# A change to a kernel

A Trainium2 kernel in Tile. Each change is traced through the code before it is run; then its result is given, and at the end why.

## The kernel

This version passes the check below. Parts that the changes do not touch are left out, as marked.

~~~python
from contextlib import ExitStack
import concourse.bass as bass
import concourse.tile as tile
from concourse import mybir
F32 = mybir.dt.float32
F32R = mybir.dt.float32r
BF16 = mybir.dt.bfloat16
I32 = mybir.dt.int32
AF = mybir.ActivationFunctionType
OP = mybir.AluOpType
AX = mybir.AxisListType
ET = mybir.EngineType
ds = bass.ds
PSUM = bass.MemoryType.PSUM
DRAM = bass.MemoryType.DRAM
P = 128
S = 14
D = 256
H = 4
F = 64
ZW = H * (F + 1)
# ... lines 22 to 26 left out
SLOPE = 0.01
NEG = -1000.0
BIG = 1e30
# ... lines 30 to 40 stand in the diff
    return bass.AP(tensor=ap.tensor, offset=ap.offset + offset, ap=dims)
def group_starts(nsub):
    return list(range(0, nsub, S)) + [nsub]
def gnn(ctx, tc, io, N, E):
    nc = tc.nc
    NSUB = -(-E // P)
    gs = group_starts(NSUB)
    G = len(gs) - 1
    KT = max(1, sum(t >= NSUB - 24 for t in gs[1:-1]))
    GU = NSUB // S
    GB = min(XB_FROM, G)
    NB = -(-N // P)
    NW = (NB + 1) * P
    SP_ = S * P
    def groups(g):
        return range(gs[g], gs[g + 1])
    def rows(t):
        return min(P, E - t * P)
    const = ctx.enter_context(tc.tile_pool(name="const", bufs=1))
    dram = ctx.enter_context(tc.tile_pool(name="dram", bufs=1, space=DRAM))
# ... lines 61 to 65 left out
    dl_tab = dram.tile([NSUB, P], BF16, name="dl_tab")
    nc.scalar.preload_act_table_set("natural_log_exp_and_others")
    src_sb = const.tile([P, NSUB], I32, name="src_sb")
    n0 = gs[1]
# ... lines 70 to 77 stand in the diff
    nc.scalar.dma_start(gf_i, io["gfl"].partition_broadcast(P))
    consts = const.tile([P, 2 * P + 1], F32, name="consts")
    nc.scalar.dma_start(consts, io["consts"])
# ... lines 81 to 96 stand in the diff
    nc.vector.memset(ones3, 1.0)
    gf = const.tile([P, 2 * G], F32, name="gf")
    nc.vector.tensor_copy(gf, gf_i)
    first, last = gf[:, :G], gf[:, G:]
    dloc = const.tile([P, NSUB], F32, name="dloc")
    pen_f = const.tile([P, NSUB + 1], F32, name="pen_f")
    RG = 10
    parts = [(0, 1)] + [(a, min(a + RG, GU)) for a in range(1, GU, RG)]
    parts = [(gs[a], gs[b], first[:, a:b]) for a, b in parts if b <= GU]
    parts += [(gs[g], gs[g + 1], first[:, g:g + 1]) for g in range(GU, G)]
    vio = const.tile([P, 2 * len(parts) + 8], F32, name="vio")
    nc.vector.memset(vio, 0.0)
    def minus_first(out, dst_i, firsts):
        k = firsts.shape[1]
        w = dst_i.shape[1]
        nc.vector.tensor_tensor(out.rearrange("p (g s) -> p g s", g=k), dst_i.rearrange("p (g s) -> p g s", g=k),
                                firsts.unsqueeze(2).to_broadcast([P, k, w // k]), op=OP.subtract)
    def positions(r, pool):
        c0, c1, firsts = parts[r]
        dst_i = pool.tile([P, RG * S], I32, tag="dst_i", name="dst_i")[:, :c1 - c0]
        nc.sync.dma_start(dst_i, io["dst_p"][:, c0:c1])
        yield
        yield
        minus_first(dloc[:, c0:c1], dst_i, firsts)
    def order(r, pool):
        c0, c1, _ = parts[r]
# ... lines 123 to 187 left out
    def tables(psum, wk):
        nc.vector.memset(negs, -BIG)
        nc.vector.tensor_scalar(gout, gf_i[:1, :G], float(N - P), None, op0=OP.min)
        nc.vector.tensor_copy(oidx, fpart[:, G - KT:])
        v0 = 2 * len(parts)
        dg = wk.tile([P, G], F32, tag="hw", name="dg")
        if G > 1:
            nc.vector.tensor_sub(dg[:, :G - 1], first[:, 1:], first[:, :G - 1])
            nc.vector.tensor_scalar(dg[:, :G - 1], dg[:, :G - 1], float(P), None, op0=OP.is_gt)
            nc.vector.tensor_reduce(vio[:, v0:v0 + 1], dg[:, :G - 1], axis=AX.X, op=OP.max)
        if G > KT:
            nc.vector.tensor_scalar(vio[:, v0 + 1:v0 + 2], first[:, G - KT - 1:G - KT], float(N - P), None,
                                    op0=OP.is_gt)
        nc.vector.tensor_scalar(vio[:, v0 + 2:v0 + 3], first[:, G - 1:], float(N - P), None, op0=OP.is_lt)
        nc.vector.tensor_scalar(dg[:, :G], nbs, float(P), None, op0=OP.is_gt)
        nc.vector.tensor_reduce(vio[:, v0 + 3:v0 + 4], dg[:, :G], axis=AX.X, op=OP.max)
        vsum = wk.tile([P, 1], F32, tag="vsum", name="vsum")
        nc.vector.tensor_reduce(vsum, vio, axis=AX.X, op=OP.add)
        nc.sync.dma_start(wc[:, :, :D], io["W_h"].rearrange("(k p) f -> p k f", p=P))
        att = wk.tile([P, 2, D], F32, tag="tt", name="att", bufs=1)
        nc.sync.dma_start(att, io["att"].partition_broadcast(P).rearrange("p (a f) -> p a f", a=2))
        yield
        yield
        ws = wk.tile([P, D], F32, tag="ag", name="ws")
        for k in range(2):
            for a in range(2):
                nc.vector.tensor_mul(ws, wc[:, k, :D], att[:, a, :])
                nc.vector.tensor_reduce(wc[:, k, D + a * H:D + (a + 1) * H],
                                        ws.rearrange("p (h f) -> p h f", h=H), axis=AX.X, op=OP.add)
        yield
        ones_m = wk.tile([P, P], F32, tag="mk", name="ones_m")
        nc.vector.memset(ones_m, 1.0 / D)
        nc.vector.memset(wc[:, :, WX - 1:], 1.0 / D)
        pm = psum.tile([P, WX - 1], F32, tag="pt", name="pm")
        for k in range(2):
            nc.tensor.matmul(pm, ones_m, wc[:, k, :WX - 1], start=(k == 0), stop=(k == 1))
        yield
        for k in range(2):
            nc.vector.tensor_sub(wc[:, k, :WX - 1], wc[:, k, :WX - 1], pm)
        pv = psum.tile([1, 1], F32, tag="pt", name="pv")
        nc.tensor.matmul(pv, vsum, ones_m[:, :1], start=True, stop=True)
        yield
        tf = wk.tile([1, 1], F32, tag="vsum", name="tf")
        nc.vector.tensor_scalar(tf, pv, 0.0, None, op0=OP.is_gt)
        nc.vector.tensor_copy(trips, tf)
    def break_columns():
        h = NSUB // 2
        for c0, c1 in ((1, h), (h, NSUB)):
            nc.vector.tensor_tensor(pen_f[:, c0:c1], dloc[:, c0:c1], dloc[:, c0 - 1:c1 - 1], op=OP.not_equal)
            nc.vector.tensor_scalar(pen_f[:, c0:c1], pen_f[:, c0:c1], -BIG, None, op0=OP.mult)
            yield
        nc.vector.memset(pen_f[:, :GU * S].rearrange("p (g s) -> p g s", s=S)[:, :, 0], -BIG)
        for g in range(GU, G):
            nc.vector.memset(pen_f[:, gs[g]:gs[g] + 1], -BIG)
        nc.vector.memset(pen_f[:, NSUB:], -BIG)
    def break_rows(psum, wk):
        gi = wk.tile([P, 2], I32, tag="gi", name="gi", bufs=1)
        nc.vector.memset(gi, -(1 << 20))
        nc.sync.dma_start(gi[:G, :1], io["gfl"][:G].unsqueeze(1))
        if G > 1:
            nc.sync.dma_start(gi[1:G, 1:], io["gfl"][G:2 * G - 1].unsqueeze(1))
        fl = wk.tile([P, 2, G], F32, tag="fl", name="fl", bufs=1)
        whole = dloc[:, :GU * S].rearrange("p (g s) -> p g s", s=S)
        for c, e in ((0, 0), (1, S - 1)):
            nc.vector.tensor_copy(fl[:, c, :GU], whole[:, :, e])
            for g in range(GU, G):
                t = gs[g] if c == 0 else gs[g + 1] - 1
                nc.vector.tensor_copy(fl[:, c, g:g + 1], dloc[:, t:t + 1])
        pr = psum.tile([P, 2, P], F32, tag="pt", name="pr")
        for c in range(2):
            nc.tensor.transpose(pr[:G, c, :], fl[:, c, :], ident)
        yield
        gf2 = wk.tile([P, 2], F32, tag="gf2", name="gf2", bufs=1)
        nc.vector.tensor_copy(gf2, gi)
        fx = wk.tile([P, P + 1], F32, tag="fx", name="fx", bufs=1)
        lx = wk.tile([P, P + 1], F32, tag="lx", name="lx", bufs=1)
        nc.vector.memset(fx[:G, P:], BIG)
        nc.vector.tensor_copy(fx[:G, :P], pr[:G, 0])
        nc.vector.tensor_sub(lx[:G, :1], gf2[:G, 1:], gf2[:G, :1])
        nc.vector.tensor_copy(lx[:G, 1:], pr[:G, 1])
        yield
        pen = wk.tile([P, 3, P + 1], F32, tag="pen", name="pen", bufs=1)
        nc.vector.memset(pen[:G], 0.0)
        nc.vector.tensor_tensor(pen[:G, 0], fx[:G], lx[:G], op=OP.not_equal)
        nc.vector.tensor_tensor(pen[:G, 1, :P], lx[:G, 1:], lx[:G, :P], op=OP.not_equal)
        nc.vector.tensor_tensor(pen[:G, 2, :P], fx[:G, 1:], fx[:G, :P], op=OP.not_equal)
        nc.vector.tensor_scalar(pen[:G], pen[:G], -BIG, None, op0=OP.mult)
        nc.sync.dma_start(pen_tab, pen[:G].rearrange("g a p -> g (a p)"))
    def place_rows(t0, psum, wk):
        w = min(P, NSUB - t0)
# ... lines 278 to 283 stand in the diff
    def rsqrt_steps(out, var, tmp):
        nc.scalar.activation(out, var, AF.Ln, bias=eps_c)
        nc.scalar.activation(out, out, AF.Exp, scale=-0.5)
        yield
        nc.vector.tensor_mul(tmp, out, out)
        yield
        nc.vector.scalar_tensor_tensor(tmp, var, LN_EPS, tmp, op0=OP.add, op1=OP.mult)
        yield
        nc.vector.tensor_scalar(tmp, tmp, -0.5, 1.5, op0=OP.mult, op1=OP.add)
        yield
        nc.vector.tensor_mul(out, out, tmp)
    def weave(*steps):
        todo = list(steps)
        while todo:
            todo = [s_ for s_ in todo if next(s_, True) is None]
    def rsqrt(*args):
        weave(rsqrt_steps(*args))
    def split3(out, v, pool):
        r = pool.tile(list(v.shape), F32, tag="split", name="split_r")
# ... lines 303 to 312 left out
        for _ in finish_steps(o, ag, h, rstd, pool):
            pass
    def finish_steps(o, ag, h, rstd, pool):
# ... lines 316 to 318 left out
        nc.vector.scalar_tensor_tensor(rd, rd, 0.0, rd, op0=OP.is_le, op1=OP.add)
        nc.vector.reciprocal(rd, rd)
        t = pool.tile([P, D], F32, tag="fin", name="fin")
        nc.vector.tensor_tensor(t.rearrange("p (h f) -> p h f", f=F), ag[:, :, :F],
                                rd.unsqueeze(2).to_broadcast([P, H, F]), op=OP.mult)
        yield
        nc.vector.scalar_tensor_tensor(t, h, rstd, t, op0=OP.mult, op1=OP.add)
# ... lines 326 to 331 left out
        next(steps)
        yield
        weave(steps)
        nc.vector.scalar_tensor_tensor(rs[:, 1:], mv[:, :1], -1.0, rs[:, :1], op0=OP.mult, op1=OP.mult)
        nc.scalar.activation(o, t, AF.Identity, bias=rs[:, 1:], scale=rs[:, :1])
# ... lines 337 to 343 stand in the diff
    cs = list(zip(cuts, cuts[1:]))
    stat = stage.enter_context(tc.tile_pool(name="stat", bufs=1))
    def mlp(hw, h2_dst, pool, pps, parts_=(None,)):
        w = len(parts_) * P
        p1 = pps.tile([P, 2, w], F32, tag="pt", name="p1")
        r1 = pool.tile([P, 2, w], F32, tag="r1", name="r1", bufs=1)
        for m in range(2):
# ... lines 351 to 369 stand in the diff
            if part is not None:
                part(p2[:, :, cols_])
    def part_stats(g, pool):
        def part(p2):
            mk = pool.tile([P, P], F32, tag="mk", name="mk")
            nc.vector.tensor_scalar(mk, iota_r, nbs[:, g:g + 1], None, op0=OP.is_lt)
# ... lines 376 to 380 left out
            for m in range(2):
                nc.vector.scalar_tensor_tensor(pm[:, m], mk, g_mean[:, m, g:g + 1], pm[:, m],
                                               op0=OP.mult, op1=OP.subtract)
                nc.scalar.activation(pm[:, m], pm[:, m], AF.Square, accum_out=g_sq[:, m, g:g + 1])
        return part
    def edge_messages(early, width, src_cols, ea, pool, gp, pe):
        xg = gp.tile([P, 2, D], F32, tag="xg", name="xg")
# ... lines 388 to 391 left out
        pt = pe.tile([P, 2, D], F32, tag="pe", name="pt")
# ... lines 393 to 402 left out
    def merge(m, v, s_, m_, q_, n_, total, d):
# ... lines 404 to 406 left out
        nc.vector.tensor_tensor(d, m_, m.unsqueeze(2).to_broadcast([P, 2, w]), op=OP.subtract)
        nc.vector.tensor_mul(d, d, d)
        nc.vector.tensor_tensor(d, d, n_.unsqueeze(1).to_broadcast([P, 2, w]), op=OP.mult)
        nc.vector.tensor_add(d, d, q_)
        nc.vector.tensor_reduce(v, d, axis=AX.X, op=OP.add)
    def stats_early(pool, wk):
# ... lines 413 to 415 left out
        yield
        if SG > 0:
            rn = pool.tile([P, 1], F32, name="st_rn")
            nc.vector.tensor_reduce(en[:, :1], nbs[:, :SG], axis=AX.X, op=OP.add)
# ... lines 420 to 425 left out
    def stats_of_groups(mv, mp):
        mean, var = mv[:, :, 0], mv[:, :, 1]
        for o, i in ((ST["es"], g_sum), (ST["em"], g_mean), (ST["eq"], g_sq)):
            nc.vector.tensor_copy(o[:, :, SE - G + SG:], i[:, :, SG:])
        merge(mean, var, ST["es"], ST["em"], ST["eq"], ST["en"], 1.0 / N, ST["dif"])
        nc.vector.tensor_scalar(var, var, 1.0 / N, 0.0, op0=OP.mult, op1=OP.max)
# ... lines 432 to 460 stand in the diff
                nc.vector.tensor_add(hw[:, :, 0], hw[:, :, 0], old)
            if g + 1 < G:
                end = nc.values_load(span_i[:1, g:g + 1], engines=[ET.DVE], min_val=0, max_val=P - 1,
                                     skip_runtime_bounds_check_because="the value is clamped")
                new = wk.tile([P, 2], F32, tag="carry", name="carry")
                nc.vector.tensor_scalar(new, pT[:, :, ds(end, 1)].rearrange("p k o -> p (k o)"), keep0[:, g:g + 1],
                                        None, op0=OP.mult)
# ... lines 468 to 474 stand in the diff
            if g < two and g % 2 == 0:
                HW[g + 1] = wk.tile([P, 2, 2 * P], F32, tag="hw", name="hw")
                yield from totals(g, acc, xw, HW[g + 1][:, :, :P])
                return
            hw = HW.pop(g, None)
            if hw is None:
                hw = wk.tile([P, 2, P], F32, tag="hw", name="hw1")
                yield from totals(g, acc, xw, hw)
                both = [g]
# ... lines 484 to 492 stand in the diff
            xw = wk.tile([P, D], F32, tag="xw", name="xw", bufs=3)
            nc.sync.dma_start(xw, io["x"][ds(base, P)])
            return xw
        def first_table():
            b_bc = be_bc.unsqueeze(1).to_broadcast([P, TB, D])
            whole = N // (TB * P) * TB * P
            todo = [(r0, r0 + TB * P, P, TB) for r0 in range(0, whole, TB * P)]
            for r0 in range(whole, N, P):
                todo.append((r0, min(r0 + P, N), min(P, N - r0), 1))
            loaded = []
            wide = pen_f.shape[1] >= TB * D
            for i in range(len(todo) + LEAD):
                if i < len(todo):
                    a0, a1, n, b = todo[i]
                    if wide and i % (LEAD + 1) == 0:
                        xr = pen_f[:, :TB * D].rearrange("p (b d) -> p b d", b=TB)
                    else:
                        xr = gp.tile([P, TB, D], F32, tag="xr", name="xr", bufs=LEAD + (not wide))
                    xr = xr[:n, :b]
                    nc.sync.dma_start(xr, io["x"][a0:a1].rearrange("(p b) d -> p b d", p=n))
                    loaded.append(xr)
                if i >= LEAD:
                    a0, a1, n, b = todo[i - LEAD]
                    xr = loaded.pop(0)
# ... lines 517 to 526 stand in the diff
            for t in range(t0, t1):
# ... lines 528 to 554 stand in the diff
        PT, XG, HL = {}, {}, {}
        def fetch(k):
            g, j0, w = pairs_[k]
            XG[k] = gp.tile([P, 2, D], F32, tag="xg", name="xg")
            for i in range(w):
                t = gs[g] + j0 + i
                nc.gpsimd.indirect_dma_start(
                    out=XG[k][:, i, :], out_offset=None, in_=io["x"] if g < GB else xb_tab,
                    in_offset=bass.IndirectOffsetOnAxis(ap=src_sb[:, t:t + 1], axis=0))
        def features(k):
            g, j0, w = pairs_[k]
            pt = PT[k] = pe.tile([P, 2, D], F32, tag="pe", name="pt")
            if g < GB:
                nc.tensor.matmul(pt[:, :w], ones3, bias3[:, :w], start=True, stop=False)
            for i in range(w):
                nc.tensor.matmul(pt[:, i, :], EA.pop(gs[g] + j0 + i), we_sb, start=not g < GB, stop=(not g < GB or i == w - 1))
        def sums(k):
            g, j0, w = pairs_[k]
            nc.vector.tensor_add(PT[k][:, :w], PT[k][:, :w], XG.pop(k)[:, :w])
        def upper(k):
            g, j0, w = pairs_[k]
            HL[k] = hlp.tile([P, 2, 2, D], F32R, tag="hl", name="hl")
            nc.scalar.activation(HL[k][:, :w, 0], PT[k][:, :w], AF.Relu)
        def lower(k):
            g, j0, w = pairs_[k]
            nc.vector.scalar_tensor_tensor(HL[k][:, :w, 1], PT.pop(k)[:, :w], 0.0, HL[k][:, :w, 0].bitcast(F32),
                                           op0=OP.max, op1=OP.subtract)
        def add_up(k):
            g, j0, w = pairs_[k]
            n = gs[g + 1] - gs[g]
            if j0 == 0:
                ACC[g] = pg.tile([P, 2, D], F32, tag="acc", name="acc")
            hl = HL.pop(k)
            for i in range(w):
                nc.tensor.matmul(ACC[g].rearrange("p a d -> p (a d)"), OH[g][:, j0 + i],
                                 hl[:, i].rearrange("p a d -> p (a d)"), start=(j0 + i == 0), stop=(j0 + i == n - 1))
        K = len(pairs_)
        firsts_ = [k for k in range(K) if pairs_[k][1] == 0]
        lasts_ = [k for k in range(K) if k + 1 == K or pairs_[k + 1][1] == 0]
        TG = max(0, min(G - 3, GB + len(parts) + 2))
        with tc.manual_schedule(engines={ET.DVE, ET.PE, ET.Activation, ET.SP}):
            def run(gen):
                for _ in gen:
# ... lines 598 to 629 stand in the diff
                    if g == GB - 1:
# ... lines 631 to 639 stand in the diff
                    if 1 <= k:
# ... lines 641 to 669 stand in the diff
                    step(rest)
                if g >= GB:
                    step(checks)
                if k < K and g == TG and pairs_[k][1] == 0:
                    while step(side):
# ... lines 675 to 694 stand in the diff
        nc.sync.dma_start(io["h2T"].rearrange("(k p) n -> p k n", p=P), h2T)
    def middle(h2T, stats, ahead=()):
        with ExitStack() as st:
            mp = st.enter_context(tc.tile_pool(name="mp", bufs=1))
            BB = CH // P
            yp = st.enter_context(tc.tile_pool(name="yp", bufs=2))
            zp = st.enter_context(tc.tile_pool(name="zp", bufs=1))
            sm = st.enter_context(tc.tile_pool(name="sm", bufs=3))
            pz = st.enter_context(tc.tile_pool(name="pz", bufs=4, space=PSUM))
# ... lines 704 to 715 left out
            late = [ci for ci, (c0, c1) in enumerate(cs) if not any(a0 <= c0 and c1 <= a1 for a0, a1, _ in ahead)]
# ... lines 717 to 725 left out
            def relus(ci, k):
# ... lines 727 to 729 left out
                nc.scalar.activation(M["hn", ci][:, k, :c1 - c0], h2T[:, k, c0:c1], AF.Relu,
                                     bias=sh[:, k:k + 1], scale=sc[:, k:k + 1])
# ... lines 732 to 749 left out
            def products(ci):
# ... lines 751 to 753 left out
                for b in range((c1 - c0) // P):
                    if b % 2 == 0:
                        qs.append(pz.tile([P, 2, 4 * P], F32, tag="pz", name="q"))
# ... lines 757 to 762 left out
            def tables_out(ci):
# ... lines 764 to 781 left out
                for q, j, n in two:
# ... lines 783 to 786 left out
                    for b in range(n):
                        nc.scalar.activation(zt[:, j + b, :ZW].rearrange("p (h f) -> p h f", f=F + 1)[:, :, :F],
                                             q[:, b, :D].rearrange("p (h f) -> p h f", f=F), AF.Copy,
                                             scale=rr[:, j + b:j + b + 1])
                for z0, z1 in ((c0, min(c1, N // P * P)), (max(c0, N // P * P), min(c1, N))):
                    if z1 > z0:
                        b0, n = (z0 - c0) // P, min(P, z1 - z0)
# ... lines 794 to 805 left out
            with tc.manual_schedule(engines={ET.DVE, ET.PE, ET.Activation, ET.SP}):
# ... lines 807 to 819 left out
                for i in range(nch + 3):
# ... lines 821 to 830 left out
                    next(d, None)
# ... lines 832 to 834 left out
                    if i in late and todo:
                        load(todo.pop(0))
# ... lines 837 to 840 left out
    stage.close()
    with ExitStack() as st:
        one = st.enter_context(tc.tile_pool(name="one2", bufs=1))
        ring = one.tile([P, RING * S, ZR], F32, name="ring")
        ohp = st.enter_context(tc.tile_pool(name="ohp2", bufs=2))
# ... lines 846 to 856 stand in the diff
        for i in range(3):
            d_ = one.tile([H, P + 1], F32, name=f"down{i}")
# ... lines 859 to 861 left out
            downs.append(d_)
            ups.append(u_)
        T = {"slot": 0}
        def size(g):
            return gs[g + 1] - gs[g]
# ... lines 867 to 870 left out
        def gather(g):
            n = size(g)
            slot = T["slot"] if T["slot"] + n <= RING * S else 0
            T["slot"] = slot + n
# ... lines 875 to 879 left out
            T["zg", g] = zg
        def loads(g):
# ... lines 882 to 884 left out
            dlb = ohp.tile([P, SP_], BF16, tag="dlb", name="dlb")
            nc.sync.dma_start(dlb[:, :n * P], dram_view(dl_tab, gs[g] * P, [[0, P], [1, n * P]]))
            edw = wk.tile([P, EW], F32, tag="edw", name="edw", bufs=9)
            nc.sync.dma_start(edw, ed_tab[ds(base, P)])
            T["dlb", g], T["edw", g] = dlb, edw
        def load_pen(g):
# ... lines 891 to 893 left out
            T["pen", g] = pen
        def load_h(g):
            base = nc.values_load(gf_i[:1, g:g + 1], engines=[ET.SP], min_val=0, max_val=N - 1,
                                  skip_runtime_bounds_check_because=IN_RANGE)
            hw = wk.tile([P, 2, P], F32, tag="hw", name="hw2")
            nc.sync.dma_start(hw, hT_tab.rearrange("(k p) n -> p k n", p=P)[:, :, ds(base, P)])
# ... lines 900 to 910 stand in the diff
            nc.scalar.copy(by_head(brk, g), pen_f[:, gs[g]:gs[g + 1]].unsqueeze(1).to_broadcast([P, H, n]))
            nc.scalar.copy(brk[:, H * n:H * n + 1], negs)
# ... lines 913 to 919 stand in the diff
                    yield
                nc.tensor.matmul(pd[:, j].rearrange("p h c -> p (h c)"), ohT[:, j * P:(j + 1) * P],
# ... lines 922 to 934 stand in the diff
            nc.vector.tensor_tensor_scan(out[:, :n], T["brk", g][:, :n], v[:, :n], -BIG, op0=OP.add, op1=OP.max)
        def scan_back(out, v, g):
            n = H * size(g)
            nc.vector.tensor_tensor_scan(out[:, :n][:, ::-1], T["brk", g][:, 1:n + 1][:, ::-1], v[:, :n][:, ::-1],
                                         -BIG, op0=OP.add, op1=OP.max)
        def logits(g):
            n = H * size(g)
            e = wk.tile([P, S * H], F32, tag="e", name="e")
            v = wk.tile([P, S * H], F32, tag="v", name="v")
            nc.vector.tensor_reduce(by_edge(e, g), T.pop(("pd", g))[:, :size(g)], axis=AX.X, op=OP.add)
            nc.vector.tensor_add(by_edge(e, g), by_edge(e, g), T["zg", g][:, :, ZW:])
            nc.vector.scalar_tensor_tensor(e[:, :n], e[:, :n], SLOPE, e[:, :n], op0=OP.mult, op1=OP.max)
            nc.vector.tensor_scalar(v[:, :n], e[:, :n], 0.0, NEG, op0=OP.is_equal, op1=OP.mult)
            nc.vector.tensor_add(v[:, :n], v[:, :n], e[:, :n])
            run = wk.tile([P, S * H], F32, tag="run", name="run")
# ... lines 950 to 956 stand in the diff
        def rows_between(g):
            pen, tr = T.pop(("pen", g)), T.pop(("tr", g))
            down, up = downs[g % 3], ups[g % 3]
            nc.vector.tensor_tensor_scan(down[:, 1:], pen[:, 1, :P], tr[:, 0], down[:, :1], op0=OP.add, op1=OP.max)
            nc.vector.tensor_tensor_scan(up[:, :P][:, ::-1], pen[:, 2, :P][:, ::-1], tr[:, 1][:, ::-1], -BIG,
                                         op0=OP.add, op1=OP.max)
            both = wk.tile([H, 2, P], F32, tag="both", name="both")
            nc.vector.tensor_add(both[:, 0], down[:, :P], pen[:, 0, :P])
# ... lines 965 to 972 stand in the diff
        def maxima(g):
            n, w = H * size(g), size(g)
            top, bk, v = T.pop(("top", g)), T.pop(("bk", g)), T.pop(("v", g))
            ends = by_head(top, g)[:, :, 0:w:w - 1]
            nc.vector.tensor_tensor(ends, ends, bk.rearrange("p c h -> p h c"), op=OP.max)
            run = wk.tile([P, S * H], F32, tag="run2", name="run2")
            scan_on(run, top, g)
# ... lines 980 to 986 stand in the diff
                dm = wk.tile([1, H], F32, tag="dm", name="dm")
                nc.vector.tensor_tensor(dm, bk[:1, 0], by_head(m, g)[:1, :, 0], op=OP.subtract)
                nc.scalar.activation(dm, dm, AF.Exp)
                T["dm", g] = dm
            T.pop(("brk", g))
        def weigh(g, j0, w):
            n = size(g)
            if j0 == 0:
                T["acc", g] = pa.tile([P, H, F + 1], F32, tag="acc", name="acc2")
            y = yp.tile([P, 2, H, F + 1], F32, tag="y", name="y")
            nc.vector.tensor_tensor(
                y[:, :w], T["zg", g][:, j0:j0 + w, :ZW].rearrange("p s (h f) -> p s h f", f=F + 1),
                by_edge(T["ex", g], g)[:, j0:j0 + w].unsqueeze(3).to_broadcast([P, w, H, F + 1]), op=OP.mult)
            for i in range(w):
                nc.tensor.matmul(T["acc", g].rearrange("p h f -> p (h f)"), T["oh", g][:, j0 + i, :],
                                 y[:, i].rearrange("p h f -> p (h f)"), start=(j0 + i == 0), stop=(j0 + i == n - 1))
        def carry(g):
            acc = T["acc", g]
            if g > 0:
                pcs = wk.tile([1, ZW], F32, tag="pcs", name="pcs")
                nc.scalar.copy(pcs, T.pop(("pc", g - 1)))
# ... lines 1008 to 1021 left out
            yield from finish_steps(o, T.pop(("acc", g)), px, T.pop(("edw", g))[:, EW - 1:], wk)
# ... lines 1023 to 1038 left out
        def run(gen):
            for _ in gen:
                pass
        def step(queue):
            while queue:
                if next(queue[0], True) is None:
                    return
                queue.pop(0)
        with tc.manual_schedule(engines={ET.DVE, ET.PE, ET.Activation, ET.SP}):
# ... lines 1048 to 1057 left out
            for i in range(G + 2):
                work = summed(i)
                units = [(g, *u) for g in work for u in pairs(g)]
                hots = [onehots(g) for g in summed(i + 1)]
                outs = [leave(g) for g in summed(i - 1) if ("acc", g) in T]
# ... lines 1063 to 1077 left out
                def some(k, parts=True):
                    for _ in range(min(k, len(units))):
                        weigh(*units.pop(0))
                        if parts:
                            next(parts_, None)
                if i == G - 1 and i > turn + 1:
                    for j in range(len(units)):
                        some(1)
                        if j % 2:
                            step(outs)
                        else:
                            step(hots)
                    while outs or hots:
                        step(outs)
                        step(hots)
                    logits(i)
                    out = [leave(g) for g in work]
                    step(out)
                    step(out)
                    rows_between(i)
                    step(out)
                    continue
# ... lines 1100 to 1106 stand in the diff
                for g in among([i - 1] if i <= turn else []):
                    rows_between(g)
                if i < G:
                    logits(i)
# ... lines 1111 to 1132 stand in the diff
            lo_f = one.tile([P, 1], F32, name="lo_f")
            lo_i = one.tile([P, 1], I32, name="lo_i")
            b_f = one.tile([P, 1], F32, name="b_f")
            nc.vector.memset(b_f, 0.0)
            with tc.For_i(0, NB, 1):
                nc.vector.tensor_scalar(lo_f, b_f, float(N - P), None, op0=OP.min)
                nc.vector.tensor_copy(lo_i, lo_f)
                nc.vector.tensor_scalar(b_f, b_f, float(P), None, op0=OP.add)
                base = nc.values_load(lo_i[:1], engines=[ET.SP, ET.Activation], min_val=0, max_val=N - P,
                                      skip_runtime_bounds_check_because="the value is a minimum with the bound")
                body(lo_f, base)
    def edge_columns(t, lo_f, pool):
# ... lines 1145 to 1148 left out
        dl = pool.tile([P, 1], F32, tag="s_dl", name="s_dl")
        nc.vector.tensor_copy(dl, dc_)
        nc.vector.tensor_sub(dl, dl, lo_f)
        oh = pool.tile([P, P], F32, tag="s_oh", name="s_oh")
        nc.vector.tensor_scalar(oh, iota_r, dl, None, op0=OP.is_equal)
        return sc_, oh
    def slow_first(h2T, lo_f, base):
        with ExitStack() as st:
            pool = st.enter_context(tc.tile_pool(name="sl0", bufs=1))
            pps = st.enter_context(tc.tile_pool(name="sl0p", bufs=1, space=PSUM))
            tot = pool.tile([P, D], F32, name="tot")
            nc.vector.memset(tot, 0.0)
            with tc.For_i(0, NSUB, 1) as t:
                sc_, oh = edge_columns(t, lo_f, pool)
# ... lines 1163 to 1166 left out
                acc = pps.tile([P, D], F32, name="s_acc")
# ... lines 1168 to 1171 left out
            pT = pps.tile([P, 2, P], F32, tag="pt", name="s_pT")
# ... lines 1173 to 1178 left out
    def slow_second(lo_f, base):
        with ExitStack() as st:
            pool = st.enter_context(tc.tile_pool(name="sl1", bufs=1))
            pps = st.enter_context(tc.tile_pool(name="sl1p", bufs=1, space=PSUM))
# ... lines 1183 to 1196 left out
            def logits(t):
                sc_, oh = edge_columns(t, lo_f, pool)
# ... lines 1199 to 1203 left out
                ohT = pool.tile([P, P], BF16, tag="s_ohT", name="s_ohT")
                nc.vector.tensor_scalar(ohT, dbc, fp, None, op0=OP.is_equal)
                pd = pps.tile([P, H, 3], F32, tag="s_pd", name="s_pd")
# ... lines 1207 to 1215 left out
            with tc.For_i(0, NSUB, 1) as t:
                zg, oh, ohT, v = logits(t)
# ... lines 1218 to 1232 left out
            with tc.For_i(0, NSUB, 1) as t:
                zg, oh, ohT, v = logits(t)
                pd = pps.tile([P, H, 3], F32, tag="s_pd", name="s_pdm")
# ... lines 1236 to 1245 left out
                acc = pps.tile([P, ZW], F32, name="s_acc1")
# ... lines 1247 to 1251 left out
    def stats_of_all(h2T):
        def stats(mv, mp):
            cuts = [(c, min(c + 512, N)) for c in range(0, N, 512)]
# ... lines 1255 to 1261 left out
    with tc.For_i(0, redo, 1):
        with tc.tile_pool(name="tab_s", bufs=1) as ts_:
# ... lines 1264 to 1270 left out
def kernel(**inputs):
# ... lines 1272 to 1275 left out
    x, src, dst, ea = a["x"], a["src"], a["dst"], a["edge_attr_128"]
    N, E = x.shape[0], src.shape[0]
    NSUB = -(-E // P)
    starts = group_starts(NSUB)
    EP = NSUB * P
# ... lines 1281 to 1291 left out
    eap = np.zeros((EP, P), ea.dtype)
# ... lines 1293 to 1318 left out
    io = {k[3:]: nc.dram_tensor(k, v.shape, mybir.dt.from_np(v.dtype), kind="ExternalInput").ap()
          for k, v in arrays.items()}
    io["out"] = nc.dram_tensor("out", (N, D), F32, kind="ExternalOutput").ap()
    for k, s in kernel.debug.items():
        io[k] = nc.dram_tensor("out_" + k, s, F32, kind="ExternalOutput").ap()
# ... lines 1324 to 1327 left out
kernel.debug = {}
~~~

## The check

Each version is built for the chip and then run in the instruction-level simulator with its race detector on. The run must end, and the outputs must be finite and agree with the reference within bounds. A version can fail by a data race, a semaphore race, a deadlock, NaN or inf, wrong values, a read of memory that it has not written, or a refusal by the build. The simulator fills memory that was never written with NaN and refuses most reads of bytes that still belong to an earlier tile. Tile gives a tile its slot at its first write; tiles of one tag take their slots in the order in which the code first writes them, while other ready work may be reordered; a deadlock over slots is found when the kernel is built.

## Change 1, to the kernel above

~~~diff
--- before.py
+++ after.py
@@ -30,11 +30,12 @@
 XB_FROM = 8
 TB = 4
 LEAD = 2
+LOOK = 3
 RING = 5
 YB = 8
-SHORT = 9
+SHORT = 7
 XTB = 4
-FIRST = 256
+FIRST = 384
 CH = 512
 IN_RANGE = "the value is an id of a node, which the kinds of inputs bound"
 def dram_view(ap, offset, dims):
@@ -70,8 +71,6 @@
     nc.sync.dma_start(src_sb[:, :n0], io["src_p"][:, :n0])
     we_sb = const.tile([P, D], F32, name="we_sb")
     nc.scalar.dma_start(we_sb, io["W_edge"])
-    be_row = const.tile([1, D], F32, name="be_row")
-    nc.scalar.dma_start(be_row, io["b_edge"])
     be_bc = const.tile([P, D], F32, name="be_bc")
     nc.scalar.dma_start(be_bc, io["b_edge"].rearrange("o d -> (o d)").partition_broadcast(P))
     gf_i = const.tile([P, 2 * G], I32, name="gf_i")
@@ -81,16 +80,17 @@
     ident = consts[:, :P]
     iota_r = consts[:, P:2 * P]
     iota_c = consts[:, 2 * P:2 * P + 1]
-    be3 = const.tile([1, 3, D], BF16, name="be3")
-    br = const.tile([1, D], F32, name="br")
-    nc.vector.tensor_copy(be3[:, 0], be_row)
-    nc.vector.tensor_sub(br, be_row, be3[:, 0])
-    nc.vector.tensor_copy(be3[:, 1], br)
-    nc.vector.tensor_sub(be3[:, 2], br, be3[:, 1])
     bias3 = const.tile([3, 2, D], BF16, name="bias3")
-    for c in range(3):
-        for i in range(2):
-            nc.scalar.dma_start(bias3[c:c + 1, i], be3[:, c])
+    def bias_rows(row):
+        be3 = row[:1, :3 * D // 2].bitcast(BF16).rearrange("p (c d) -> p c d", c=3)
+        br = row[:1, 2 * D:3 * D]
+        nc.vector.tensor_copy(be3[:, 0], be_bc[:1])
+        nc.vector.tensor_sub(br, be_bc[:1], be3[:, 0])
+        nc.vector.tensor_copy(be3[:, 1], br)
+        nc.vector.tensor_sub(be3[:, 2], br, be3[:, 1])
+        for c in range(3):
+            for i in range(2):
+                nc.scalar.dma_start(bias3[c:c + 1, i], be3[:, c])
     nil = const.tile([P, 1, 1], F32, name="nil")
     nc.vector.memset(nil, 0.0)
     ones3 = const.tile([3, P], BF16, name="ones3")
@@ -278,6 +278,7 @@
         pr = psum.tile([P, P], F32, tag="pt", name="pr2")
         nc.tensor.transpose(pr[:w], dloc[:, t0:t0 + w], ident)
         yield
+        yield
         pb = wk.tile([P, P], BF16, tag="pb", name="pb")
         nc.scalar.copy(pb[:w], pr[:w])
         nc.sync.dma_start(dl_tab[t0:t0 + w], pb[:w])
@@ -337,7 +338,7 @@
     stage = ExitStack()
     tab = stage.enter_context(tc.tile_pool(name="tab", bufs=1))
     h2T = tab.tile([P, 2, NW], F32, name="h2T")
-    eap = stage.enter_context(tc.tile_pool(name="eap", bufs=2))
+    eap = stage.enter_context(tc.tile_pool(name="eap", bufs=3))
     cuts = [0] + [min(c0, NB * P) for c0 in range(FIRST, NB * P + CH, CH)]
     if cuts[-1] - cuts[-2] > P:
         cuts.insert(-1, cuts[-1] - P)
@@ -351,19 +352,18 @@
             for k in range(2):
                 nc.tensor.matmul(p1[:, m, :], w1_sb[:, k, m * P:(m + 1) * P], hw[:, k, :w],
                                  start=(k == 0), stop=(k == 1))
-            yield
+            yield 1 if m == 0 else 4
         for m in range(2):
             nc.scalar.activation(r1[:, m, :], p1[:, m, :], AF.Relu, bias=b1_c[:, m:m + 1])
-        yield
         p2 = pps.tile([P, 2, w], F32, tag="pt", name="p2")
         for m in range(2):
             for k in range(2):
                 nc.tensor.matmul(p2[:, m, :], w2_sb[:, k, m * P:(m + 1) * P], r1[:, k, :],
                                  start=(k == 0), stop=(k == 1))
-            yield
+            yield 1 if m == 0 else 4
         for i, part in enumerate(parts_):
             if i:
-                yield
+                yield 1
             cols_ = slice(i * P, (i + 1) * P)
             for m in range(2):
                 nc.scalar.activation(h2_dst(m, i), p2[:, m, cols_], AF.Identity, bias=b2_c[:, m:m + 1])
@@ -432,29 +432,23 @@
         nc.vector.tensor_add(mean, mean, b2_c)
     AHEAD = []
     with ExitStack() as st:
-        gp = st.enter_context(tc.tile_pool(name="gp", bufs=14))
+        gp = st.enter_context(tc.tile_pool(name="gp", bufs=11))
         ldp = st.enter_context(tc.tile_pool(name="ldp", bufs=1))
         wk = st.enter_context(tc.tile_pool(name="wk", bufs=2))
-        hlp = st.enter_context(tc.tile_pool(name="hlp", bufs=4))
-        ohp = st.enter_context(tc.tile_pool(name="ohp", bufs=2))
-        pi = st.enter_context(tc.tile_pool(name="pi", bufs=1, space=PSUM))
-        pe = st.enter_context(tc.tile_pool(name="pe", bufs=4, space=PSUM))
+        hlp = st.enter_context(tc.tile_pool(name="hlp", bufs=6))
+        ohp = st.enter_context(tc.tile_pool(name="ohp", bufs=3))
+        pe = st.enter_context(tc.tile_pool(name="pe", bufs=5, space=PSUM))
         pg = st.enter_context(tc.tile_pool(name="pg", bufs=2, space=PSUM))
         pps = st.enter_context(tc.tile_pool(name="pps", bufs=1, space=PSUM))
-        carried, turned = [None], set()
-        row0 = pi.tile([P, 3 * P], F32, name="row0")
-        iota_p = row0[:, :P]
-        nc.vector.tensor_copy(iota_p, iota_r)
+        carried = [None]
         def totals(g, acc, xw, hw):
             ag = wk.tile([P, D], F32, tag="ag", name="ag")
             nc.vector.scalar_tensor_tensor(ag, xw, opem[:, g:g + 1], acc[:, 1], op0=OP.mult, op1=OP.add)
             nc.vector.tensor_add(ag, ag, acc[:, 0])
-            yield
-            pT = row0[:, P:].rearrange("p (k n) -> p k n", k=2)
+            pT = acc[:, 0].rearrange("p (k n) -> p k n", k=2)
             for k in range(2):
                 nc.tensor.transpose(pT[:, k, :], ag[:, k * P:(k + 1) * P], ident)
-            yield
-            turned.add(g)
+            yield 3
             nc.scalar.copy(hw, pT)
             old = carried[0]
             if old is not None:
@@ -468,7 +462,6 @@
                 if old is not None:
                     nc.vector.scalar_tensor_tensor(new, old, whole0[:, g:g + 1], new, op0=OP.mult, op1=OP.add)
                 carried[0] = new
-            yield
         HW = {}
         def flush(g, acc, xw):
             two = G - G % 2 - 2
@@ -484,9 +477,12 @@
             else:
                 yield from totals(g, acc, xw, hw[:, :, P:])
                 both = [g - 1, g]
+            yield -1
             bases = [nc.values_load(gf_i[:1, q:q + 1], engines=[ET.Activation], min_val=0, max_val=N - 1,
                                     skip_runtime_bounds_check_because=IN_RANGE) for q in both]
             yield from mlp(hw, lambda m, i: h2T[:, m, ds(bases[i], P)], wk, pps, [part_stats(q, wk) for q in both])
+            if len(both) > 1:
+                room[0] = 3
         def window(g):
             base = nc.values_load(gf_i[:1, g:g + 1], engines=[ET.SP], min_val=0,
                                   max_val=N - 1, skip_runtime_bounds_check_because=IN_RANGE)
@@ -517,10 +513,10 @@
                     nc.vector.tensor_tensor(xr, xr, b_bc[:n, :b], op=OP.add)
                     nc.sync.dma_start(xb_tab[a0:a1].rearrange("(p b) d -> p b d", p=n), xr)
                 yield
-        def pieces(m):
-            t0, t1 = gs[2 * m], gs[min(2 * m + 2, G)]
-            ea_t = eap.tile([P, 2 * SP_], F32, tag="ea", name="ea_t")
-            cuts = [0, 2, 8, t1 - t0] if m == 0 else [0, t1 - t0]
+        def pieces(g):
+            t0, t1 = gs[g], gs[g + 1]
+            ea_t = eap.tile([P, SP_], F32, tag="ea", name="ea_t")
+            cuts = [0, 2, 8, t1 - t0] if g == 0 else [0, t1 - t0]
             for c0, c1 in zip(cuts, cuts[1:]):
                 if c1 > c0:
                     nc.sync.dma_start(ea_t[:, c0 * P:c1 * P], io["eaT"][:, (t0 + c0) * P:(t0 + c1) * P])
@@ -528,27 +524,32 @@
                 EA[t] = ea_t[:, (t - t0) * P:(t - t0 + 1) * P]
         def ahead():
             c0 = AHEAD[-1][1] if AHEAD else 0
-            c1 = max([c for c in cuts if c0 <= c <= c0 + SP_], default=c0)
+            c1 = max([c for c in cuts if c0 <= c <= c0 + SP_ // 2], default=c0)
             if c1 > c0:
-                xa = eap.tile([P, 2 * SP_], F32, tag="ea", name="ea_x")
+                xa = eap.tile([P, SP_], F32, tag="ea", name="ea_x")
                 xa = xa[:, :2 * (c1 - c0)].rearrange("p (k n) -> p k n", k=2)
                 nc.sync.dma_start(xa, io["xT"].rearrange("(k p) n -> p k n", p=P)[:, :, c0:c1])
                 AHEAD.append((c0, c1, xa))
         def hot(g):
             n = gs[g + 1] - gs[g]
-            OH[g] = ohp.tile([P, S, P], F32R, tag="oh", name="oh")
+            oh = OH[g] = ohp.tile([P, S, P], F32R, tag="oh", name="oh")
+            if g == 0:
+                nc.vector.tensor_tensor(oh[:, :n], iota_r.unsqueeze(1).to_broadcast([P, n, P]),
+                                        dloc[:, gs[g]:gs[g] + n].unsqueeze(2).to_broadcast([P, n, P]), op=OP.is_equal)
+                return
+            for i in range(n):
+                nc.scalar.activation(oh[:, i], iota_r, AF.Square, bias=dloc[:, gs[g] + i:gs[g] + i + 1], scale=-1.0)
+                if i % 3 == 2:
+                    yield
             h = (n + 1) // 2
             for c0, c1 in ((0, h), (h, n)):
                 if c1 > c0:
-                    dl = dloc[:, gs[g] + c0:gs[g] + c1]
-                    nc.vector.tensor_tensor(OH[g][:, c0:c1], iota_p.unsqueeze(1).to_broadcast([P, c1 - c0, P]),
-                                            dl.unsqueeze(2).to_broadcast([P, c1 - c0, P]), op=OP.is_equal)
+                    nc.scalar.activation(oh[:, c0:c1], oh[:, c0:c1].bitcast(F32), AF.Relu, bias=1.0, scale=-2.0)
                 yield
         def zeros():
             for c0 in range(0, NW, 640):
                 nc.scalar.copy(h2T[:, :, c0:min(c0 + 640, NW)], nil.to_broadcast([P, 2, min(640, NW - c0)]))
-                if c0 % 1280:
-                    yield
+                yield
         pairs_ = [(g, j0, min(2, gs[g + 1] - gs[g] - j0)) for g in range(G) for j0 in range(0, gs[g + 1] - gs[g], 2)]
         EA, OH, ACC, XW = {}, {}, {}, {}
         early = stats_early(stat, wk)
@@ -598,32 +599,44 @@
                     pass
             run(positions(0, ldp))
             pieces(0)
+            bias_rows(gp.tile([P, TB * D], F32, tag="xr", name="row", bufs=LEAD))
             run(hot(0))
             load_rest()
             XW[0] = window(0)
+            if G > 1:
+                pieces(1)
             side = [positions(r, ldp) for r in range(1, len(parts))]
             rest = [first_table()]
             checks = [order(r, ldp) for r in range(len(parts))]
-            hots, flushes, final = iter(()), [], []
+            hots, active, extras, room = iter(()), [], [], [0]
             fill = zeros()
-            extras = [place_rows(t0, pps, wk) for t0 in range(0, NSUB, P)]
-            for f in (0, 1):
-                if f < K:
-                    fetch(f)
-                    features(f)
+            for f in range(min(LOOK, K)):
+                fetch(f)
+                features(f)
             def step(queue):
                 while queue:
                     if next(queue[0], True) is None:
                         return True
                     queue.pop(0)
                 return False
+            def drive(k, hurry):
+                for a in list(active):
+                    if k >= a[0] and (a[2] > 0 or active[0] is a):
+                        a[2] = next(a[1], 0)
+                        if a[2] == 0:
+                            active.remove(a)
+                        else:
+                            a[0] = k + (1 if hurry else abs(a[2]))
+                            if a[2] < 0:
+                                a[2] = -1
             for k in range(K + 2):
                 g = pairs_[min(k, K - 1)][0]
+                hurry = g >= G - 2
                 if k < K and pairs_[k][1] == 0:
                     hots = hot(g + 1) if g + 1 < G else iter(())
-                    if g % 2 == 0 and g + 2 < G:
-                        pieces(g // 2 + 1)
-                    elif g % 2 == 0:
+                    if g + 2 < G:
+                        pieces(g + 2)
+                    else:
                         ahead()
                     if g + 1 < G:
                         XW[g + 1] = window(g + 1)
@@ -631,9 +644,9 @@
                         while step(rest):
                             pass
                 j = k - firsts_[g] if k < K else 99
-                if k + 2 < K:
-                    fetch(k + 2)
-                    features(k + 2)
+                if k + LOOK < K:
+                    fetch(k + LOOK)
+                    features(k + LOOK)
                 if k < K:
                     sums(k)
                     upper(k)
@@ -641,29 +654,27 @@
                         lower(k - 1)
                 elif k == K:
                     lower(k - 1)
-                fresh = k - 2 in lasts_
                 if k >= 2:
                     add_up(k - 2)
                     if k - 2 in lasts_:
-                        run(fill)
                         gg = pairs_[k - 2][0]
-                        flushes.append(flush(gg, ACC.pop(gg), XW.pop(gg)))
-                        if gg == G - 1:
-                            final.append(flushes[-1])
-                        if gg > TG and extras:
-                            flushes.append(extras.pop(0))
+                        active.append([k + (1 if hurry else 4), flush(gg, ACC.pop(gg), XW.pop(gg)), 1])
                 if k == min(2, K - 1):
                     places_rest()
-                if j >= 3:
+                if k == (31 if G > 8 else 1):
+                    run(fill)
+                elif 2 <= k < 31 and k % 3:
+                    next(fill, None)
+                if j >= 1:
                     next(hots, None)
                 if k < K and pairs_[min(k + 1, K - 1)][0] != g:
                     run(hots)
-                if k < 7:
-                    next(fill, None)
-                if k < K and not (fresh and len(flushes) == 1):
-                    step(flushes)
-                    if len(flushes) > 1 or g >= G - 2:
-                        step(flushes)
+                drive(k, hurry)
+                if room[0]:
+                    room[0] -= 1
+                    if extras and next(extras[0], True) is not None:
+                        extras.pop(0)
+                        room[0] = 0
                 if len(side) >= len(parts) - 1 or not rest:
                     step(side)
                 if 2 <= k < K and k % 2 == 0:
@@ -675,20 +686,16 @@
                         pass
                     while step(checks):
                         pass
-                    flushes.append(tables(pps, wk))
-                    extras = [break_columns(), break_rows(pps, wk)] + extras
+                    extras = [tables(pps, wk), break_columns(), break_rows(pps, wk)]
+                    extras += [place_rows(t0, pps, wk) for t0 in range(0, NSUB, P)]
                 if k == K - 1:
                     ahead()
                 if k == max(0, K - 6):
                     run(early)
-            if final and final[0] in flushes:
-                flushes.remove(final[0])
-                while G > 1 and G - 2 not in turned:
-                    step(flushes)
-                for _ in range(3):
-                    next(final[0], None)
-                flushes.append(final[0])
-            for q in (side, rest, checks, flushes, extras):
+            while active:
+                k += 1
+                drive(k, True)
+            for q in (side, rest, checks, extras):
                 while step(q):
                     pass
     if "h2T" in io:
@@ -846,11 +853,10 @@
         wk = st.enter_context(tc.tile_pool(name="wk2", bufs=3))
         yp = st.enter_context(tc.tile_pool(name="yp2", bufs=YB))
         ps = st.enter_context(tc.tile_pool(name="ps2", bufs=1, space=PSUM))
-        pa = st.enter_context(tc.tile_pool(name="pa2", bufs=3, space=PSUM))
-        cst = ps.tile([P, P + 2 * S * H + 4 * H], F32, name="cst")
-        pds = ps.tile([P, 3, S, H, 3], F32, name="pds")
-        iota_p = cst[:, :P]
-        nc.vector.tensor_copy(iota_p, iota_r)
+        pa = st.enter_context(tc.tile_pool(name="pa2", bufs=2, space=PSUM))
+        exs = ps.tile([P, 2, S * H], F32, name="exs")
+        pds = [ps.tile([P, S, H, 3], F32, name=f"pds{i}") for i in range(2)]
+        trbk = ps.tile([P, 2 * P + 4 * H], F32, name="trbk")
         niota = one.tile([P, 1], F32, name="niota")
         nc.vector.tensor_scalar(niota, iota_c, -1.0, None, op0=OP.mult)
         downs, ups = [], []
@@ -900,11 +906,11 @@
             T["hw", g] = hw
         def places(g):
             n = size(g)
-            ohT = ohp.tile([P, SP_], BF16, tag="ohT", name="ohT")
+            ohT = ohp.tile([P, SP_], BF16, tag="ohT", name="ohT", bufs=3)
             nc.scalar.activation(ohT[:, :n * P], T.pop(("dlb", g))[:, :n * P], AF.Square, bias=niota)
             T["ohT", g] = ohT
             yield
-            nc.scalar.activation(ohT[:, :n * P], ohT[:, :n * P], AF.Relu, bias=1.0, scale=-1.0)
+            nc.scalar.activation(ohT[:, :n * P], ohT[:, :n * P], AF.Relu, bias=1.0, scale=-2.0)
         def breaks(g):
             n = size(g)
             brk = wk.tile([P, S * H + 1], F32, tag="brk", name="brk", bufs=5)
@@ -913,7 +919,7 @@
             T["brk", g] = brk
         def dst_parts(g):
             n = size(g)
-            pd = T["pd", g] = pds[:, g % 3]
+            pd = T["pd", g] = pds[g % 2]
             ohT = T.pop(("ohT", g))
             for j in range(n):
                 if j and j % 2 == 0:
@@ -922,13 +928,15 @@
                                  T["edw", g].bitcast(BF16)[:, :3 * H], start=True, stop=True)
         def onehots(g):
             n = size(g)
-            T["oh", g] = ohp.tile([P, S, P], F32, tag="oh", name="oh", bufs=3)
+            oh = T["oh", g] = ohp.tile([P, S, P], F32, tag="oh", name="oh", bufs=3)
+            for i in range(n):
+                nc.scalar.activation(oh[:, i], iota_r, AF.Square, bias=dloc[:, gs[g] + i:gs[g] + i + 1], scale=-1.0)
+                if i % 4 == 3:
+                    yield
             h = (n + 1) // 2
             for c0, c1 in ((0, h), (h, n)):
                 if c1 > c0:
-                    nc.vector.tensor_tensor(
-                        T["oh", g][:, c0:c1], iota_p.unsqueeze(1).to_broadcast([P, c1 - c0, P]),
-                        dloc[:, gs[g] + c0:gs[g] + c1].unsqueeze(2).to_broadcast([P, c1 - c0, P]), op=OP.is_equal)
+                    nc.scalar.activation(oh[:, c0:c1], oh[:, c0:c1], AF.Relu, bias=1.0, scale=-2.0)
                 yield
         def scan_on(out, v, g):
             n = H * size(g)
@@ -950,7 +958,7 @@
             scan_on(run, v, g)
             top = wk.tile([P, S * H], F32, tag="top", name="top")
             scan_back(top, run, g)
-            tr = ps.tile([H, 2, P], F32, tag="tr", name="tr")
+            tr = trbk[:H, :2 * P].rearrange("h (c p) -> h c p", c=2)
             nc.tensor.transpose(tr[:, 0], by_head(top, g)[:, :, size(g) - 1], ident)
             nc.tensor.transpose(tr[:, 1], by_head(top, g)[:, :, 0], ident)
             T["v", g], T["top", g], T["tr", g] = v, top, tr
@@ -965,8 +973,8 @@
             nc.vector.tensor_add(both[:, 1], up[:, 1:], pen[:, 0, 1:])
             if g + 1 < G:
                 nc.scalar.copy(downs[(g + 1) % 3][:, :1], down[:, P:])
-            b0 = P + 2 * S * H + g % 2 * 2 * H
-            bk = cst[:, b0:b0 + 2 * H].rearrange("p (c h) -> p c h", c=2)
+            b0 = 2 * P + g % 2 * 2 * H
+            bk = trbk[:, b0:b0 + 2 * H].rearrange("p (c h) -> p c h", c=2)
             for c in range(2):
                 nc.tensor.transpose(bk[:, c], both[:, c], ident[:H, :H])
             T["bk", g] = bk
@@ -980,7 +988,7 @@
             m = wk.tile([P, S * H], F32, tag="m", name="m")
             scan_back(m, run, g)
             nc.vector.tensor_sub(v[:, :n], v[:, :n], m[:, :n])
-            ex = cst[:, P + (g % 2) * S * H:P + (g % 2 + 1) * S * H]
+            ex = exs[:, g % 2]
             nc.scalar.activation(ex[:, :n], v[:, :n], AF.Exp)
             T["ex", g] = ex
             if g > 0:
@@ -1100,7 +1108,6 @@
                 while out:
                     step(out)
                 step(outs)
-                step(hots)
                 some(1, False)
                 step(spots)
                 step(spots)
@@ -1111,22 +1118,24 @@
                 some(1)
                 step(hots)
                 some(1)
+                step(hots)
                 some(1)
                 step(outs)
+                step(hots)
                 for g in among([i] if i >= turn else []):
                     rows_between(g)
                 some(1)
+                step(hots)
                 step(outs)
                 some(1)
-                step(outs)
                 step(hots)
                 while outs:
                     step(outs)
-                some(len(units))
+                while units or hots:
+                    some(1)
+                    step(hots)
                 for _ in parts_:
                     pass
-                while hots:
-                    step(hots)
     def blocks(body):
         with ExitStack() as st:
             one = st.enter_context(tc.tile_pool(name="slow", bufs=1))
~~~

### Trace

1. The diff, hunk by hunk.
   - Constants: `LOOK = 3`, `SHORT` 7, `FIRST` 384.
   - `be_row`, `be3` and `br` leave the const pool. `bias_rows(row)` works in a `gp` tile of tag `xr`.
   - `place_rows` gains a yield.
   - `eap` goes to 3 tiles of half the size, one per group.
   - `mlp` and `totals` yield numbers. `pT` moves from `row0` into `acc[:, 0]`.
   - Pools: `gp` 11, `hlp` 6, `ohp` 3, `pe` 5; `pi` is removed.
   - `hot(g)` moves to ScalarE, as Square then Relu, for g > 0, and `next(hots, None)` moves from `j >= 3` to `j >= 1`.
   - `flushes` becomes `active`, driven by `drive`, and `room` gates `extras`.
   - Second half: `cst`, `pds` and `tr` become `exs`, two `pds` tiles and `trbk`; `pa` drops to 2; `onehots` moves to ScalarE; the Relu scale becomes -2.0.

2. Does `bias_rows` stay inside its row? `row` is `[P, TB * D]` = 1024 fp32. `:3 * D // 2` is 384 fp32, which is 768 bf16 = 3 x 256. `br` takes columns 512 to 767, so nothing overlaps. `be_bc[:1]` is loaded by an earlier `dma_start`. `be3` columns are written by VectorE before the DMAs read them, and Tile orders those. `bias3` is filled before `features(0)` is traced. Closed.

3. PSUM in the first half: `pe` 5 + `pg` 2 + `pps` 1 = 8 banks, exactly the 8 that the Trainium skill's PSUM page gives. Before it was 1 + 4 + 2 + 1 = 8. `pe` and `acc` tiles are 2 x 256 x 4 = 2048 bytes, one bank. In the second half `exs` (448 bytes), two `pds` (672 each) and `trbk` (272 x 4 = 1088) take 4 banks, and `pa` takes 2. For the tiles that the change touches that is 6, as before (`cst`, `pds`, `tr`, `pa` 3). It fits.

4. `totals` now transposes into `acc[:, 0]`. The reads of `acc[:, 1]` and `acc[:, 0]` into `ag` are traced first, and the transposes read `ag`, so a true dependency puts them after both VectorE reads. The bank then holds `pT` until `nc.scalar.copy(hw, pT)` and the `ds(end, 1)` read. The next `start` into that slot waits for the tile's release. Values stay right.

5. Are the one-hot values right? `Square(-iota + dloc)` is 0 on a match and at least 1 for other integers. `Relu(1 - 2q)` gives 1 and 0. Scale -2.0 only adds margin for a rounded square. The `.bitcast(F32)` view of an F32R tile keeps its shape, and the write is in place on one engine with Tile's waits. The arithmetic holds where `dloc` holds data.

6. Who writes `dloc[:, gs[1]:]` before `hot(1)` reads it? The writer is `minus_first(dloc[:, c0:c1], dst_i, firsts)` in `positions(1, ldp)`, part 1, which starts at group 1. Only `run(positions(0, ldp))` runs before the loop, and it covers columns 0 to 13. The other parts sit in `side`, which is stepped only by `if len(side) >= len(parts) - 1 or not rest: step(side)`, late in each trip, and by the later drain at `TG` and at the end. Trips with G > 1 and seven pairs per group:
   - k = 0: `hots = hot(1)`; j = 0, so no `next`. `step(side)` issues the `dst_i` DMA and stops at the first yield.
   - k = 1: j = 1, so `next(hots, None)` runs. It traces three activations with `bias=dloc[:, gs[1] + i:gs[1] + i + 1]`, columns 14, 15 and 16. Only afterwards does `step(side)` move to the second yield, with no write.
   - k = 2: `next(hots, None)` traces columns 17, 18 and 19. Then `step(side)` finally traces `minus_first` for part 1.
   - k = 3: columns 20 to 22 are read after that write.
   Six columns are therefore read before their write is traced.

7. Can something else order the write first? Tile derives dependencies from traced order, so `minus_first` becomes a write after that read and waits for it; the read waits for nothing in those columns. The block is inside `tc.manual_schedule` for VectorE and ScalarE. `load_rest()` is left out, but the columns have `positions(1)` as their visible writer. The old `if j >= 3` first stepped `hot(1)` at k = 3, one trip after the write at k = 2, which agrees with that. The last group of the old order also closes the count: `hot` has six yields for n = 14, which fit j = 1 to 6, so the start was moved for pacing while the part-1 schedule stayed.

8. Consequence: `dloc` is a single const tile whose columns 14 to 19 have never been written, so the bias points at bytes that hold the simulator's NaN fill. If the read were let through, `OH[1]` slices 0 to 5 would carry it into `add_up` and `ACC[1]`. No race is needed: the read and the later write are ordered, the wrong way round.

9. Remaining places.
   - `pieces(g)` loads the group two ahead into 3 `ea` slots. `features(k + 3)` reaches at most the next group's third pair, so `EA` is filled in time.
   - `ahead` allows 896 columns, and 2 x 896 = 1792 = `SP_`, which fits.
   - `drive` gets integers from every yield in `totals`, `mlp` and `flush`, and 0 on exhaustion, so an entry is always removed.
   - Could `extras` take the single `pt` slot between the two halves of an `mlp`'s `p1` on TensorE? `room` opens only after a pair's `mlp` ends and for 3 trips, while the next pair's flush is several trips behind. Possible only with odd tails, and not reached first.
   - `pds[g % 2]` and the shared `trbk` bank rest on Tile's serialisation of same-bank accesses.

10. The fault in step 6 is met at k = 1, certain on every schedule with more than one group, ahead of anything merely possible in step 9. The forecast is a read of never-written bytes of `dloc`, which would show as NaN if the read itself were let through.

Verdict before the run: it reads memory that it has not written, or goes out of bounds (chance of passing: 10 in 100).

### Result

The version deadlocked.

~~~text
DeadlockException: Deadlock detected!
Tile ea_t_4895 (needed by I-4896, InstDMACopy from kernel.py::522) is waiting for a slot of tag 'ea' of pool 'eap' (bufs=3); all of that tag's slots are held by ea_t_4357, ea_t_4536, ea_t_4717.
Tile p1_4809 (needed by I-4811, InstMatmult from kernel.py::353) is waiting for a slot of tag 'pt' of pool 'pps' (bufs=1); all of that tag's slots are held by pm_4780.
Tile xg_5087 (needed by I-5090, InstDMACopy from kernel.py::562) is waiting for a slot of tag 'xg' (without tag= or offset=, a tile's tag is its name) of pool 'gp' (bufs=11); all of that tag's slots are held by xg_4813, xg_4834, xg_4853, xg_4878, xg_4902, xg_4923, xg_4953, xg_4973, xg_4992, xg_5011, xg_5047.
If the tiles on a line above must be live at the same time, raise bufs= for their tag or give some of them another tag.
  line 1333, in kernel: with tile.TileContext(nc) as tc, ExitStack() as ctx:
~~~

## Trying a fix

`p1_4809` of `mlp` waits for the one `pt` slot, held by `pm_4780` of `tables`; the `ea_t` and `xg` lines follow from it. `tables` takes six steps, `pm` in the fourth and its release in the fifth, and `room` grants three a window. A window spans three trips, j = 6, 0 and 1. With TG odd, `extras` is set at its j = 0, after that trip's countdown, so one step is left, at j = 1, and the next window ends on `pm`. `p1` follows at j = 2; the subtractions wait for a later window, behind `sums` that need matmuls queued after `p1`. The line `room[0] = 3` with its ungated countdown sets this off. Under `hurry`, windows can also overlap `p1`. The repair tried here starts `extras` on a fresh window and bars `mlp` while one is open. Step 6's early read of `dloc` is mended too.

~~~diff
--- before.py
+++ after.py
@@ -622,5 +622,5 @@
             def drive(k, hurry):
                 for a in list(active):
-                    if k >= a[0] and (a[2] > 0 or active[0] is a):
+                    if k >= a[0] and (a[2] > 0 or (active[0] is a and not room[0])):
                         a[2] = next(a[1], 0)
                         if a[2] == 0:
@@ -630,4 +630,9 @@
                             if a[2] < 0:
                                 a[2] = -1
+                if room[0]:
+                    room[0] -= 1
+                    if extras and next(extras[0], True) is not None:
+                        extras.pop(0)
+                        room[0] = 0
             for k in range(K + 2):
                 g = pairs_[min(k, K - 1)][0]
@@ -666,14 +671,9 @@
                 elif 2 <= k < 31 and k % 3:
                     next(fill, None)
-                if j >= 1:
+                if j >= (1 if g else 3):
                     next(hots, None)
                 if k < K and pairs_[min(k + 1, K - 1)][0] != g:
                     run(hots)
                 drive(k, hurry)
-                if room[0]:
-                    room[0] -= 1
-                    if extras and next(extras[0], True) is not None:
-                        extras.pop(0)
-                        room[0] = 0
                 if len(side) >= len(parts) - 1 or not rest:
                     step(side)
@@ -689,4 +689,5 @@
                     extras = [tables(pps, wk), break_columns(), break_rows(pps, wk)]
                     extras += [place_rows(t0, pps, wk) for t0 in range(0, NSUB, P)]
+                    room[0] = 0
                 if k == K - 1:
                     ahead()
~~~

Each extra now runs in whole windows of three steps: `tables` in two, the others in one, so no `pt` tile stays open when `p1` is traced, and the final `while active` loop counts windows down as well. `hot(1)` starts at k = 3, after `minus_first` at k = 2. The gate delays the last `mlp` calls and so keeps `hw` tiles longer; the two slots still suffice by count. The unrun second half, with `trbk` and two `pds` tiles, remains the larger risk. Chance of passing: 66 in 100.

The patched version passed the check.

The run confirms that the deadlock is gone; the patched version was not run on a chip. The patch cures the fault for the check. Resetting `room[0]` at the assignment mends the misalignment behind the reported hold. The gate on `mlp` and the countdown inside `drive` guard the `hurry` trips, and no run tested them alone, nor the later start of `hot(1)`. Given up are two early steps of `hot(1)` and the overlap of a window with an `mlp`.

## Why change 1 failed

A tile in a one-slot tag must get its last read, in traced order, before the next tile of that tag is written, unless nothing ahead of that read waits for the new tile. The rule comes from the code and the message: `manual_schedule` fixes the order of each engine that it lists. Before the change, `tables` was appended to `flushes`, the queue that held the `mlp` calls, and `step` always advanced its head, so `tables` ran to its end before a later `mlp` began.

For `hot(1)` the rule is that Tile takes dependencies from traced order, so a read traced before its only visible write gets nothing to wait for. The old `j >= 3` protected it.

On a chip. The build stops while the instructions are being ordered, so no program exists and nothing reaches a chip.

The trace in hindsight. Step 9 went wrong. It asked whether `extras` could take `pt` between the halves of an `mlp`, and closed with "Possible only with odd tails, and not reached first". The reverse was not asked: an `mlp` starting while `tables` is suspended with `pm` live. Its premise that "the next pair's flush is several trips behind" is false as well: with seven pairs per group and away from the `hurry` trips, and with g the odd group whose `mlp` opens `room`, the flush of group g+2 starts at trip 7g+26, before `room` opens at 7g+27, and its `p1` is traced at 7g+30, the trip after the grant ends. Counting the yields of `tables` against `room[0] = 3`, and noting that `room[0] -= 1` runs with `extras` empty, shows the misalignment when `TG` is odd; the parity itself depends on sizes that are not printed.

Step 10's ranking was also false: a deadlock over slots is found when the kernel is built, before any read happens.

Steps 6 and 7 hold on the code: part of `hot(1)` is traced before `minus_first` writes its columns. No run showed that NaN, since the build stopped first. The patched version does not have it: `j >= (1 if g else 3)` starts `hot(1)` after the write at k = 2.

To carry over. When generators that share a one-slot tag are advanced by a step budget, count the yields between a tile's first write and last read, and check what budget is left over when the queue is filled.
